# A change to a kernel

A Trainium2 kernel in raw Bass. Each change is traced through the code before it is run; then its result is given, and at the end why.

## The inputs

The reference program's inputs, by name, type and shape:

~~~text
L0_attn_x: float32 [16, 512, 128]
L0_attn_Wq: float32 [16, 64, 128]
L0_attn_bq: float32 [16, 64]
L0_attn_Wk: float32 [16, 64, 128]
L0_attn_bk: float32 [16, 64]
L0_attn_Wv: float32 [16, 64, 128]
L0_attn_bv: float32 [16, 64]
L0_attn_proj: float32 [1024, 128]
L0_ffn_W: float32 [128, 128]
L0_ffn_Wp: float32 [32, 128]
L0_ffn_bp: float32 [32]
L0_ffn_sim: float32 [32, 4]
L0_ffn_temp: float32 [1]
L0_ffn_Wd0: float32 [1, 128]
L0_ffn_Wu0: float32 [128, 1]
L0_ffn_Wd1: float32 [2, 128]
L0_ffn_Wu1: float32 [128, 2]
L0_ffn_Wd2: float32 [4, 128]
L0_ffn_Wu2: float32 [128, 4]
L0_ffn_Wd3: float32 [8, 128]
L0_ffn_Wu3: float32 [128, 8]
~~~

## The kernel

This version passes the check below. Parts that the changes do not touch are left out, as marked.

~~~python
from contextlib import ExitStack
import concourse.bass as bass
from concourse import mybir
F32 = mybir.dt.float32
F32R = mybir.dt.float32r
ALU = mybir.AluOpType
ACT = mybir.ActivationFunctionType
AX_X = mybir.AxisListType.X
P = 128
NBATCH, S, E = 16, 512, 128
H, DH = 16, 64
NPAIR = H // 2
NBLK = S // P
RANKS = (1, 2, 4, 8)
NEXP = len(RANKS)
RMAX = max(RANKS)
PROJ = 32
PARTS, PART = 3, NEXP * RMAX
GATED = PARTS * PART
NRD = PROJ + PART
LN_EPS = 1e-5
CLAMP_MAX = 4.605170185988092
L2_EPS = 1e-12
L2_EPS_SQ = 1e-24
INV_SCALE = 1.0 / DH ** 0.5
MASKED = -1e30
HUGE = 3e38
UNITS = NPAIR * NBLK
OCT = 8
NOCT = H // OCT
OCT_PAIRS = OCT // 2
OCT_STEPS = OCT_PAIRS * NBLK
ROWS = S // H
LAG_T = 3
LAG_PV = (9, 9)
LAG_Z = 10
LAG_OUT = ((27, 31, 35, 39), (25, 27, 31, 35))
NROT = 4
JOBS = {}
LEAD = {"k": NBLK, "q": NBLK + 1}
for _p in range(NPAIR):
    for _kind in LEAD:
        JOBS[(NBLK * _p - LEAD[_kind]) % UNITS] = (_kind, _p)
JOBS[5] = ("router", 0)
JOBS[25] = ("xt", 0)
JOBS[26] = ("gated", 0)
V_STEPS = (29, 30, 2, 6, 10, 14, 18, 21)
for _n, _s in enumerate(V_STEPS):
    JOBS[_s] = ("v", _n)
AHEAD = (25, 27, 28, 29, 30, 31)
MOVED_STEPS = sorted(_s for _s in JOBS if JOBS[_s][0] in LEAD)
KEY_AHEAD = max(_s for _s in JOBS if JOBS[_s][0] == "k")
COPIES = {"q": 4, "k": 4}
HI_KINDS = ("q", "k", "xt")
STEP_ROUTER, STEP_GATED = 5, 26
STEP_EVAC, STEP_BASE, STEP_OUT, STEP_FINAL, STEP_LORA = 20, 23, 22, 23, 29
STEPS_STATS, STEP_AGGR, STEP_VAR = (15, 19), 20, 21
STEP_XRES = 28
STEP_PRODUCTS, STEP_UNORM, STEP_EXPERTS = 8, 12, 17
R_CHAIN = 14
R_FIRST = 23
def bank_of(s):
    return s % 2
def count_jobs(s, kinds=None):
    jobs = [j for j in JOBS if bank_of(j) == bank_of(s) and (kinds is None or JOBS[j][0] in kinds)]
    return len([j for j in jobs if j in AHEAD]) + len([j for j in jobs if j <= s]), len(jobs)
class Counts:
    def __init__(self, eng, b):
        self.eng, self.b, self.base = eng, b, {}
    def at(self, per_batch, k):
        if isinstance(self.b, int):
            return self.b * per_batch + k
        if per_batch not in self.base:
            self.base[per_batch] = self.eng.snap(self.b * per_batch)
        return self.base[per_batch] + k if k else self.base[per_batch]
    def fixed(self, value):
        if not isinstance(value, int):
            self.eng.compute_val(value)
        return value
    def head(self, s, h):
        return self.at(2 * UNITS, 2 * s + h + 1)
    def unit(self, s):
        return self.at(UNITS, s + 1)
    def values(self, p, h):
        return self.at(H, 2 * p + h + 1)
    def pair(self, p):
        return self.at(NPAIR, p + 1)
    def moved(self, p):
        per_pair = 16 * (COPIES["q"] + COPIES["k"])
        return self.at(per_pair * NPAIR // 2, per_pair * (p // 2 + 1))
    def oct(self, o):
        return self.at(NOCT, o + 1)
    def job(self, s, back=0):
        n, per_batch = count_jobs(s)
        return self.at(per_batch, n - back * per_batch)
    def hi(self, s, back=0):
        n, per_batch = count_jobs(s, HI_KINDS)
        return self.at(per_batch, n - back * per_batch)
def due(s, lag, every, first, tail):
    n, rest = divmod(s - lag, every)
    return None if rest or (first and n < 0) or (tail and n >= 0) else n
def wait(eng, semaphore, value):
    if not isinstance(value, int) or value > 0:
        eng.wait_ge(semaphore, value)
def own(h):
    return slice(DH * h, DH * h + DH)
def other(h):
    return own(1 - h)
def width(s):
    return P * (s % NBLK + 1)
def build(nc, x, Wq, bq, Wk, bk, Wv, bv, proj, W, Wp, bp, sim, temp, Wd, Wu, out):
    with ExitStack() as ctx:
        def sb(name, shape, dt=F32):
            return ctx.enter_context(nc.sbuf_tensor(name, shape, dt))
        def psum(name):
            return ctx.enter_context(nc.psum_tensor(name, [P, S], F32))
        def sem(name):
            return ctx.enter_context(nc.semaphore(name))
# ... lines 119 to 122 left out
        jobp = [psum(f"jobp{n}") for n in range(2)]
# ... lines 124 to 158 left out
        xt = sb("xt", [P, S])
        xt_hi = sb("xt_hi", [P, S], F32R)
        xt_lo = sb("xt_lo", [P, S], F32R)
        xq_hi = sb("xq_hi", [P, S], F32R)
        xq_lo = sb("xq_lo", [P, S], F32R)
# ... lines 164 to 193 left out
        gated = sb("gated", [P, NBLK, PART])
# ... lines 195 to 226 left out
        ln_chain = sem("ln_chain")
        var_ready = sem("var_ready")
        rstd_ready = sem("rstd_ready")
        xn_ready = sem("xn_ready")
        s_ready = sem("s_ready")
        sm_ready = sem("sm_ready")
        p_ready = sem("p_ready")
        r_ready = sem("r_ready")
        pn_ready = sem("pn_ready")
        t_ready = sem("t_ready")
        pt_ready = [sem(f"pt_ready{h}") for h in range(2)]
        pv_ready = sem("pv_ready")
        z_hi_ready = sem("z_hi_ready")
        z_ready = sem("z_ready")
        o_ready = sem("o_ready")
        y_copied = sem("y_copied")
        y_ready = sem("y_ready")
        final_ready = sem("final_ready")
        job_ready = [sem(f"job_ready{n}") for n in range(2)]
        job_hi = [sem(f"job_hi{n}") for n in range(2)]
        job_done = [sem(f"job_done{n}") for n in range(2)]
        ln_centred = sem("ln_centred")
        products_ready = sem("products_ready")
        unorm_ready = sem("unorm_ready")
        unorm_clamped = sem("unorm_clamped")
        unorm_root = sem("unorm_root")
        lg_ready = sem("lg_ready")
        lg_exp = sem("lg_exp")
        gated_ready = sem("gated_ready")
        r_chain = sem("r_chain")
        def z_views(p):
            both = zp[:].rearrange("p (r c) -> p c r", c=NPAIR)
            o, n = p // OCT_PAIRS % 2, p % OCT_PAIRS
            high, low = (z[:, o, :, 2 * n:2 * n + 2, :].rearrange("p c h r -> p c (h r)") for z in (z_hi, z_lo))
            return high, both, low
        def evens_first(t):
            return t.rearrange("p (i q t) -> p i t q", q=P // 2, t=2)
        def by_parity(t):
            return t.rearrange("p (i t q) -> p i t q", q=P // 2, t=2)
        block = ctx.enter_context(nc.Block())
        n_small = 3 + 2 * NEXP
        @block.sync
        def _(sp):
            def tok(t):
                return t.rearrange("(n p) e -> p n e", p=P)
            sp.dma_start(xin[:], tok(x[0])).then_inc(xin_loaded, 16)
            def load_weights(n, w):
                sp.dma_start(w_in[n], w.rearrange("(c a) d e -> (a d) c e", a=2)).then_inc(w_loaded[n], 16)
# ... lines 275 to 295 left out
            def rows(t, b):
                if isinstance(b, int):
                    return tok(t[b])
                return t[bass.ds(b, 1), :, :].rearrange("o (n p) e -> p (o n) e", p=P)
            def move(c, s):
                kind, n = JOBS[s]
                bank, moved = bank_of(s), qk_moved[n % 2]
                sp.wait_ge(job_hi[bank], c.hi(s))
                for h in range(2):
                    if kind == "q":
# ... lines 306 to 311 left out
                if kind == "q":
                    sp.wait_ge(job_done[bank], c.job(s))
                    for h in range(2):
                        sp.dma_start(q_parts[other(h), h, n % 2, :].bitcast(F32),
                                     q_lo[own(h), n % 2, :].bitcast(F32)).then_inc(moved, 16)
            def batch(b):
                c = Counts(sp, b)
                first, last = b == 0 if isinstance(b, int) else False, b is last_batch
                if not last:
                    sp.wait_ge(xn_ready, c.at(1, 1))
                    sp.dma_start(xin[:], rows(x, b + 1)).then_inc(xin_loaded, 16)
                for s in MOVED_STEPS:
                    if s < STEP_FINAL:
                        move(c, s)
                if not first:
                    sp.wait_ge(final_ready, c.at(1, 0))
                    sp.dma_start(rows(out, b - 1), osb[:]).then_inc(out_stored, 16)
                for s in MOVED_STEPS:
                    if s >= STEP_FINAL and not (last and s in AHEAD):
                        move(c, s)
                    if s == STEP_XRES:
                        if not first:
                            sp.wait_ge(out_stored, c.at(16, 0))
                        sp.dma_start(xres[:], rows(x, b)).then_inc(xres_loaded, 16)
            last_batch = NBATCH - 1
            for s in MOVED_STEPS:
                if s in AHEAD:
                    move(Counts(sp, -1), s)
            batch(0)
            for b in range(1, last_batch):
# ... lines 342 to 347 left out
        def _(pool):
# ... lines 349 to 354 left out
            nc.gpsimd.memset(small_in[:, 1:3, :], 0.0).then_inc(zeroed, 1)
            nc.gpsimd.memset(bv_rows, 0.0).then_inc(zeroed, 1)
            nc.gpsimd.memset(k_low[:].bitcast(F32), 0.0).then_inc(zeroed, 1)
            nc.gpsimd.memset(token_heads, 1.0).then_inc(zeroed, 1)
            nc.gpsimd.memset(late_rows[:], -1.0).then_inc(zeroed, 1)
            for e in range(NEXP):
                nc.gpsimd.memset(ramp[:, :, e:e + 1], float(NEXP - e)).then_inc(zeroed, 1)
            pool.wait_ge(zeroed, 11 + NEXP)
            nc.gpsimd.affine_select(out=ident[:], in_=ident[:], compare_op=ALU.not_equal, fill=1.0,
                                    base=0, pattern=[[-1, P]], channel_multiplier=1).then_inc(consts_ready, 1)
            for odd in range(2):
                pool.wait_ge(consts_ready, 1 + odd)
                diagonal = mask[64 * odd:64 * odd + 64, S - P:S]
                nc.gpsimd.affine_select(out=diagonal, in_=diagonal, compare_op=ALU.is_ge, fill=MASKED,
                                        base=odd, pattern=[[-1, P]], channel_multiplier=2).then_inc(consts_ready, 1)
            def layernorm(c):
                pool.wait_ge(var_ready, c.at(1, 2))
                nc.gpsimd.tensor_tensor(rstd[:], var_eps[:], power[:, 0, :], ALU.pow).then_inc(rstd_ready, 1)
                nc.gpsimd.tensor_tensor(xn[:], xin[:], meanvar[:, :, 0:1].to_broadcast([P, NBLK, E]), ALU.subtract)\
                    .then_inc(ln_centred, 1)
                pool.wait_ge(ln_centred, c.at(1, 2))
                pool.wait_ge(rstd_ready, c.at(1, 2))
                nc.gpsimd.tensor_tensor(xn[:], xn[:], rstd[:].unsqueeze(2).to_broadcast([P, NBLK, E]), ALU.mult)\
                    .then_inc(xn_ready, 1)
            pool.wait_ge(consts_ready, 3)
            layernorm(Counts(pool, -1))
            def rows_from(tile, step, base):
                nc.gpsimd.affine_select(out=tile, in_=tile, compare_op=ALU.is_ge, fill=0.0, base=base,
                                        pattern=[[step, tile.shape[1]]], channel_multiplier=-ROWS * step)\
                    .then_inc(heads_marked, 1)
            rows_from(token_heads, 1, ROWS * GATED)
            pool.wait_ge(heads_marked, 1)
            rows_from(token_heads, -1, ROWS - 1 - ROWS * GATED)
            nc.gpsimd.affine_select(out=late_rows[:], in_=late_rows[:], compare_op=ALU.is_ge, fill=0.0,
                                    base=-(GATED + H), pattern=[[0, 1]], channel_multiplier=1).then_inc(heads_marked, 1)
            pool.wait_ge(heads_marked, 2)
            nc.gpsimd.tensor_tensor(gated_t[:], token_heads[:, 0:S], token_heads[:, S:2 * S], ALU.add)\
                .then_inc(heads_marked, 1)
            pool.wait_ge(heads_marked, 4)
            def pad_low_keys(c, s, setup=False):
                n = JOBS[s][1]
                made = c.fixed(c.job(s))
                scaled = 0 if setup else c.fixed(c.head(s, 1))
                pool.wait_ge(zeroed, 11 + NEXP)
                if not setup:
                    pool.wait_ge(pn_ready, scaled)
                pool.wait_ge(job_done[bank_of(s)], made)
                for h in range(2):
                    nc.gpsimd.tensor_copy(k_low[own(h), h, n % 2, :], k_lo[own(h), :].bitcast(F32))\
                        .then_inc(low_padded, 1)
                pool.wait_ge(low_padded, c.values(n + (NPAIR if s in AHEAD else 0), 1))
            pad_low_keys(Counts(pool, -1), KEY_AHEAD, setup=True)
            pool.wait_ge(proj_loaded, 16)
            nc.gpsimd.tensor_copy(proj_hi[:], projs).then_inc(proj_split, 1)
            pool.wait_ge(proj_split, 1)
            nc.gpsimd.tensor_tensor(proj_lo[:], projs, proj_hi[:].bitcast(F32), ALU.subtract).then_inc(proj_split, 1)
            pool.wait_ge(simsq_ready, 1)
            nc.gpsimd.tensor_tensor(sim_norm[:, 1, :], sim_norm[:, 0, :], power[:, 1, 0:NEXP], ALU.pow)\
                .then_inc(simnorm_ready, 1)
            def normalise(c, s):
                pool.wait_ge(r_ready, c.unit(s))
                for h in range(2):
                    part = prob[:, s % NROT, h, 0:width(s)]
                    scale = rden[:, s % NROT, h:h + 1].to_broadcast([P, width(s)])
                    nc.gpsimd.tensor_tensor(part, part, scale, ALU.mult).then_inc(pn_ready, 1)
            def batch(b, last):
                c = Counts(pool, b)
                for s in range(UNITS):
                    if s == STEP_UNORM:
                        squared = c.fixed(c.at(1, 1))
                        pool.wait_ge(consts_ready, 3)
                        pool.wait_ge(unorm_ready, squared)
                        nc.gpsimd.tensor_scalar(unorm[:, 1, :], unorm[:, 0, :], L2_EPS_SQ, None, ALU.max)\
                            .then_inc(unorm_clamped, 1)
                        pool.wait_ge(unorm_clamped, c.at(1, 1))
                        nc.gpsimd.tensor_tensor(unorm[:, 2, :], unorm[:, 1, :], power[:, 0, :], ALU.pow)\
                            .then_inc(unorm_root, 1)
                    if s == STEP_PRODUCTS:
                        pool.wait_ge(simn_ready, 1)
                        pool.wait_ge(job_done[bank_of(STEP_ROUTER)], c.job(STEP_ROUTER))
                        nc.gpsimd.tensor_tensor(usq[:], u[:], u[:], ALU.mult)
                        nc.gpsimd.tensor_tensor(uprod[:], u[:].unsqueeze(2).to_broadcast([P, NBLK, NEXP, PROJ]),
                                                simn[:].unsqueeze(1).to_broadcast([P, NBLK, NEXP, PROJ]), ALU.mult)\
                            .then_inc(products_ready, 1)
                    normalise(c, s)
                    if s in JOBS and JOBS[s][0] == "k" and not (last and s in AHEAD):
                        pad_low_keys(c, s)
                    if s == STEP_VAR and not last:
                        layernorm(c)
            batch(0, False)
            for b in range(1, NBATCH - 1):
                batch(b, False)
            batch(NBATCH - 1, True)
        @block.scalar
        def _(act):
            def weights(n):
                for bank in (2 * n, 2 * n + 1):
                    act.wait_ge(wbank_ready, bank + 1)
                    nc.scalar.activation(w_hi[n][:, S * (bank % 2):S * (bank % 2) + S], weight_banks[bank][:], ACT.Copy)\
                        .then_inc(w_hi_ready, 1)
            def job(c, s, back=0):
                kind, n = JOBS[s]
                bank = bank_of(s)
                if kind not in HI_KINDS and kind != "v":
                    return
                act.wait_ge(job_ready[bank], c.job(s, back))
                if kind == "v":
                    nc.scalar.activation(v_sb[:, n % NBLK, S * (n // NBLK):S * (n // NBLK) + S], jobp[bank][:], ACT.Copy,
                                         scale=INV_SCALE).then_inc(job_done[bank], 1)
                    return
                if kind == "xt":
                    nc.scalar.activation(xt_hi[:], jobp[bank][:], ACT.Copy)
                    nc.scalar.activation(by_parity(xq_hi[:]), evens_first(jobp[bank][:]), ACT.Copy)
                    nc.scalar.activation(xt[:], jobp[bank][:], ACT.Copy).then_inc(job_hi[bank], 1)
                elif kind == "k":
                    nc.scalar.activation(k_hi[:], jobp[bank][:], ACT.Identity,
                                         bias=bqk[:, NPAIR + n:NPAIR + n + 1]).then_inc(job_hi[bank], 1)
                else:
                    nc.scalar.activation(q_hi[:, n % 2, :], jobp[bank][:], ACT.Identity,
                                         bias=bqk[:, n:n + 1]).then_inc(job_hi[bank], 1)
            def evacuate_z(c, p):
                act.wait_ge(pv_ready, c.values(p, 1))
                if p % OCT_PAIRS == 0:
                    wait(act, o_ready, c.oct(p // OCT_PAIRS - 2))
                nc.scalar.activation(*z_views(p)[0:2], ACT.Copy).then_inc(z_hi_ready, 1)
            def evacuate_sum(c):
                act.wait_ge(o_ready, c.at(NOCT, 0))
                nc.scalar.activation(y_t[:], outp[:], ACT.Copy).then_inc(y_copied, 1)
            def exponentials(c, s):
                for h in range(2):
                    act.wait_ge(sm_ready, c.head(s, h))
                    part = prob[:, s % NROT, h, 0:width(s)]
                    nc.scalar.activation(part, part, ACT.Exp,
                                         bias=nmax[:, s % NROT, h:h + 1], scale=-1.0,
                                         accum_out=den[:, s % NROT, h:h + 1]).then_inc(p_ready, 1)
            def evacuate_pt(c, s):
                act.wait_ge(t_ready, c.head(s, 0))
                i, p = s % NBLK, s // NBLK
                if i == 0:
                    wait(act, pv_ready, c.values(p - 2, 0))
                src = ptp[0][:, 0:width(s)].rearrange("p (j q) -> p j q", q=P)
                nc.scalar.activation(pt[:, p % 2, 0, 0:i + 1, P * i:P * i + P], src, ACT.Copy)\
                    .then_inc(pt_ready[0], 1)
            weights(0)
            weights(1)
            act.wait_ge(bqk_ready, 1)
            for s in AHEAD:
                job(Counts(act, -1), s)
                if JOBS[s][0] == "xt":
                    weights(2)
                if JOBS[s][0] == "k":
                    act.wait_ge(temp_ready, 1)
                    nc.scalar.activation(gate_scale[:], temp_c[:], ACT.Exp).then_inc(gate_scale_ready, 1)
            def step(c, s, first=False, last=False, tail=False):
                p = due(s, LAG_Z, NBLK, first, tail)
                if p is not None:
                    evacuate_z(c, p)
                if not tail:
                    if s - 1 in JOBS and not (last and s - 1 in AHEAD):
                        job(c, s - 1)
                    if s == 0 and not first:
                        job(c, UNITS - 1, back=1)
                    if s == STEP_EXPERTS:
                        act.wait_ge(lg_ready, c.at(1, 1))
                        nc.scalar.activation(lg[:, 3, :, :], lg[:, 2, :, :], ACT.Exp).then_inc(lg_exp, 1)
                unit = due(s, LAG_T, 1, first, tail)
                if unit is not None:
                    evacuate_pt(c, unit)
                if not tail:
                    exponentials(c, s)
                if s == STEP_EVAC and not first:
                    evacuate_sum(c)
            def batch(b, first, last):
                c = Counts(act, b)
                for s in range(UNITS):
                    step(c, s, first, last)
            batch(0, True, False)
            for b in range(1, NBATCH - 1):
                batch(b, False, False)
            batch(NBATCH - 1, False, True)
            c = Counts(act, NBATCH)
            for s in range(STEP_EVAC + 1):
                step(c, s, tail=True)
        @block.vector
        def _(dve):
            def statistics(c, half):
                dve.wait_ge(xin_loaded, c.at(16, 32))
                for n in range(2 * half, 2 * half + 2):
                    last = nc.vector.bn_stats(stats[:, n, :], xin[:, n, :])
                if half == 1:
                    last.then_inc(ln_chain, 1)
            def aggregates(c):
                dve.wait_ge(ln_chain, c.at(2, 3))
                nc.vector.memset(eps[:], LN_EPS)
                for n in range(NBLK):
                    last = nc.vector.bn_aggr(meanvar[:, n, :], stats[:, n, :])
                last.then_inc(ln_chain, 1)
            def variances(c):
                dve.wait_ge(ln_chain, c.at(2, 4))
                nc.vector.tensor_tensor(var_eps[:], meanvar[:, :, 1], eps[:], ALU.add).then_inc(var_ready, 1)
            def job(c, s, back=0):
                kind, n = JOBS[s]
                bank = bank_of(s)
                src = jobp[bank]
                if kind == "v":
                    return
                if kind in HI_KINDS:
                    dve.wait_ge(job_hi[bank], c.hi(s, back))
                else:
                    dve.wait_ge(job_ready[bank], c.job(s, back))
                if kind == "k":
                    done = nc.vector.scalar_tensor_tensor(
                        out=k_lo[:], in0=src[:], scalar=bqk[:, NPAIR + n:NPAIR + n + 1],
                        in1=k_hi[:].bitcast(F32), op0=ALU.add, op1=ALU.subtract)
                elif kind == "q":
                    done = nc.vector.scalar_tensor_tensor(
                        out=q_lo[:, n % 2, :], in0=src[:], scalar=bqk[:, n:n + 1],
                        in1=q_hi[:, n % 2, :].bitcast(F32), op0=ALU.add, op1=ALU.subtract)
                elif kind == "xt":
                    nc.vector.tensor_tensor(xt_lo[:], src[:], xt_hi[:].bitcast(F32), ALU.subtract)
                    done = nc.vector.tensor_tensor(by_parity(xq_lo[:]), evens_first(src[:]),
                                                   by_parity(xq_hi[:].bitcast(F32)), ALU.subtract)
                elif kind == "router":
                    rd = src[:, 0:NBLK * NRD].rearrange("p (n r) -> p n r", r=NRD)
                    nc.vector.tensor_tensor(u[:], rd[:, :, 0:PROJ],
                                            bp_b[:].unsqueeze(1).to_broadcast([P, NBLK, PROJ]), ALU.add)
                    done = nc.vector.tensor_copy(dn[:], rd[:, :, PROJ:NRD])
                else:
                    done = nc.vector.tensor_copy(gated_t[0:GATED, :], src[0:GATED, :])
                done.then_inc(job_done[bank], 1)
            before = Counts(dve, -1)
            for half in range(2):
                statistics(before, half)
            aggregates(before)
            variances(before)
            links = [0]
            def link(ins):
                links[0] += 1
                ins.then_inc(setup_chain, 1)
                dve.wait_ge(setup_chain, links[0])
            def weights(n):
                for bank in (2 * n, 2 * n + 1):
                    dve.wait_ge(w_hi_ready, bank + 1)
                    cols = slice(S * (bank % 2), S * (bank % 2) + S)
                    nc.vector.tensor_tensor(w_lo[n][:, cols], weight_banks[bank][:], w_hi[n][:, cols].bitcast(F32),
                                            ALU.subtract).then_inc(w_lo_ready, 1)
            weights(0)
            dve.wait_ge(bqk_bank_ready, 1)
            nc.vector.tensor_copy(bqk[:], jobp[0][:, 0:2 * NPAIR]).then_inc(bqk_ready, 1)
            weights(1)
            for s in AHEAD:
                job(before, s)
                if JOBS[s][0] == "xt":
                    weights(2)
                    dve.wait_ge(sim_loaded, 32)
# ... lines 610 to 613 left out
            link(nc.vector.tensor_copy(up_parts[:, 1, :], up))
            nc.vector.tensor_tensor(up_parts[:, 2, :], up, up_parts[:, 0, :].bitcast(F32), ALU.subtract)\
                .then_inc(up_ready, 1)
            link(nc.vector.tensor_tensor(sim_sq[:], sim_b[:], sim_b[:], ALU.mult))
            nc.vector.tensor_reduce(sim_norm[:, 0, :], sim_sq[:].rearrange("p a b -> p b a"), AX_X, ALU.add)\
                .then_inc(simsq_ready, 1)
            def rest():
                dve.wait_ge(proj_split, 2)
                dve.wait_ge(small_bank_ready, 1)
                link(nc.vector.tensor_copy(wt_hi[:], zp[:, 0:P]))
                nc.vector.tensor_tensor(wt_lo[:], zp[:, 0:P], wt_hi[:].bitcast(F32), ALU.subtract).then_inc(small_ready, 1)
                nc.vector.tensor_copy(wrd[:], zp[:, P:P + NRD]).then_inc(small_ready, 1)
                nc.vector.tensor_copy(wut[0:GATED, :], zp[0:GATED, 2 * P:3 * P]).then_inc(small_ready, 1)
# ... lines 627 to 634 left out
            def value_bias():
                dve.wait_ge(bias_bank_ready, 1)
                dve.wait_ge(heads_marked, 4)
                link(nc.vector.tensor_copy(bias_hi[GATED:P, :], outp[GATED:P, 0:E]))
                link(nc.vector.scalar_tensor_tensor(
                    out=wut[GATED:P, :], in0=bias_hi[GATED:P, :].bitcast(F32), scalar=late_rows[GATED:P, 0:1],
                    in1=outp[GATED:P, 0:E], op0=ALU.mult, op1=ALU.add))
            def reciprocals(c, s):
                dve.wait_ge(p_ready, c.head(s, 1))
                nc.vector.reciprocal(rden[:, s % NROT, :], den[:, s % NROT, :]).then_inc(r_ready, 1)
            def maximum(c, s):
                cols = width(s)
                for h in range(2):
                    scored, turned = c.fixed(c.head(s, h)), c.fixed(c.head(s - NROT, h))
                    dve.wait_ge(consts_ready, 3)
                    dve.wait_ge(s_ready, scored)
                    wait(dve, t_ready, turned)
                    nc.vector.tensor_tensor_reduce(
                        out=prob[:, s % NROT, h, 0:cols], in0=scores[h][:, 0:cols], in1=mask[:, S - cols:S],
                        scale=-INV_SCALE, scalar=HUGE, op0=ALU.add, op1=ALU.min,
                        accum_out=nmax[:, s % NROT, h:h + 1]).then_inc(sm_ready, 1)
            def evacuate_pt(c, s):
                dve.wait_ge(t_ready, c.head(s, 1))
                i, p = s % NBLK, s // NBLK
                if i == 0:
                    wait(dve, pv_ready, c.values(p - 2, 1))
                src = ptp[1][:, 0:width(s)].rearrange("p (j q) -> p j q", q=P)
                nc.vector.tensor_copy(pt[:, p % 2, 1, 0:i + 1, P * i:P * i + P], src).then_inc(pt_ready[1], 1)
            def low_z(c, p):
                dve.wait_ge(z_hi_ready, c.pair(p))
                high, both, low = z_views(p)
                nc.vector.tensor_tensor(low, both, high.bitcast(F32), ALU.subtract).then_inc(z_ready, 1)
            def final(c):
                dve.wait_ge(y_ready, c.at(1, 0))
                dve.wait_ge(xres_loaded, c.at(16, 0))
                nc.vector.tensor_tensor(osb[:].rearrange("p n e -> p (n e)"), jobp[bank_of(STEP_OUT)][:],
                                        xres[:].rearrange("p n e -> p (n e)"), ALU.add).then_inc(final_ready, 1)
            def router(c, t):
                def prior(n):
                    dve.wait_ge(r_chain, c.at(R_CHAIN, n))
                def over_experts(m):
                    return m.unsqueeze(2).to_broadcast([P, NBLK, NEXP])
                t -= R_FIRST
                logits, shifted, exps, weights, chosen, ranked, first, routed = (lg[:, n, :, :] for n in range(1, 9))
                if t == 0:
                    dve.wait_ge(products_ready, c.at(1, 1))
                    nc.vector.tensor_reduce(unorm[:, 0, :], usq[:], AX_X, ALU.add).then_inc(unorm_ready, 1)
                    nc.vector.tensor_reduce(lg[:, 0, :, :], uprod[:], AX_X, ALU.add).then_inc(r_chain, 1)
                if t == 4:
                    dve.wait_ge(unorm_root, c.at(1, 1))
                    prior(1)
                    nc.vector.tensor_tensor(logits, lg[:, 0, :, :], over_experts(unorm[:, 2, :]), ALU.mult)\
                        .then_inc(r_chain, 1)
                if t == 5:
                    prior(2)
                    nc.vector.tensor_reduce(row[:, 0, :], logits, AX_X, ALU.max).then_inc(r_chain, 1)
                if t == 6:
                    prior(3)
                    nc.vector.tensor_tensor(shifted, logits, over_experts(row[:, 0, :]), ALU.subtract)\
                        .then_inc(lg_ready, 1)
                if t == 13:
                    dve.wait_ge(lg_exp, c.at(1, 1))
                    nc.vector.tensor_reduce(row[:, 1, :], exps, AX_X, ALU.add).then_inc(r_chain, 1)
                if t == 14:
                    prior(4)
                    nc.vector.reciprocal(row[:, 2, :], row[:, 1, :]).then_inc(r_chain, 1)
                if t == 15:
                    prior(5)
                    nc.vector.tensor_tensor(weights, exps, over_experts(row[:, 2, :]), ALU.mult).then_inc(r_chain, 1)
                if t == 16:
                    prior(6)
                    nc.vector.tensor_reduce(row[:, 3, :], weights, AX_X, ALU.max).then_inc(r_chain, 1)
# ... lines 707 to 723 left out
                if t == 22:
                    prior(12)
                    nc.vector.tensor_tensor(gated[:].rearrange("p n (e r) -> p n e r", r=RMAX),
                                            dn[:].rearrange("p n (e r) -> p n e r", r=RMAX),
                                            routed.unsqueeze(3).to_broadcast([P, NBLK, NEXP, RMAX]), ALU.mult)\
                        .then_inc(r_chain, 1)
                if t == 23:
                    prior(13)
                    nc.vector.tensor_copy(gated_parts[:, :, 0:PARTS:2, :],
                                          gated[:].unsqueeze(2).to_broadcast([P, NBLK, 2, PART])).then_inc(r_chain, 1)
                if t == 24:
                    prior(14)
                    nc.vector.tensor_tensor(gated_parts[:, :, 1, :], gated[:],
                                            gated_parts[:, :, 0, :].bitcast(F32), ALU.subtract)\
                        .then_inc(gated_ready, 1)
            def step(c, s, first=False, last=False, tail=False):
                if not tail:
                    maximum(c, s)
                    router(c, 2 * s)
# ... lines 743 to 765 left out
                router(c, 2 * s + 1)
            def batch(b, first, last):
                c = Counts(dve, b)
                for s in range(UNITS):
                    step(c, s, first, last)
                    if first and s == 1:
                        rest()
                    if first and s == 3:
                        value_bias()
# ... lines 775 to 782 left out
        def _(pe):
            def job(c, s):
                kind, n = JOBS[s]
                bank = bank_of(s)
                dst = jobp[bank]
                if s == STEP_OUT + 2:
                    wait(pe, final_ready, c.at(1, 0))
                wait(pe, job_done[bank], c.job(s) - 1)
                if kind in ("q", "k"):
                    w = 0 if kind == "q" else 1
                    cols = slice(P * n, P * n + P)
                    high, low = (xq_hi, xq_lo) if kind == "q" else (xt_hi, xt_lo)
                    for a, m in ((w_hi, high), (w_hi, low), (w_lo, high)):
                        done = nc.tensor.matmul(dst[:], a[w][:, cols], m[:], start=a is w_hi and m is high,
                                                stop=a is w_lo)
                elif kind == "v":
                    cols, keys = slice(S * (n // NBLK), S * (n // NBLK) + S), slice(P * (n % NBLK), P * (n % NBLK) + P)
                    for a, m in ((xt_hi, w_hi), (xt_hi, w_lo), (xt_lo, w_hi)):
                        done = nc.tensor.matmul(dst[:], a[:, keys], m[2][:, cols], start=a is xt_hi and m is w_hi,
                                                stop=a is xt_lo)
                elif kind == "xt":
                    pe.wait_ge(xn_ready, c.at(1, 2))
                    for i in range(NBLK):
                        done = nc.tensor.transpose(dst[:, P * i:P * i + P], xn[:, i, :], ident[:])
                elif kind == "router":
                    pe.wait_ge(small_ready, 3)
                    for i in range(NBLK):
                        done = nc.tensor.matmul(dst[:, NRD * i:NRD * i + NRD], xt[:, P * i:P * i + P], wrd[:],
                                                start=True, stop=True)
                else:
                    pe.wait_ge(gated_ready, c.at(1, 1))
                    for i in range(NBLK):
                        done = nc.tensor.transpose(dst[0:PARTS * PART, P * i:P * i + P],
                                                   gated_parts[:, i, :, :].rearrange("p a b -> p (a b)").bitcast(F32),
                                                   ident[:])
                done.then_inc(job_ready[bank], 1)
            def weights(n):
                pe.wait_ge(w_loaded[n], 16)
                for bank in (2 * n, 2 * n + 1):
                    for j in range(4):
                        last = nc.tensor.transpose(weight_banks[bank][:, P * j:P * j + P],
                                                   w_in[n][:, 4 * (bank % 2) + j, :], ident[:])
                    last.then_inc(wbank_ready, 1)
            pe.wait_ge(consts_ready, 1)
            weights(0)
# ... lines 828 to 843 left out
            def rest():
                pe.wait_ge(small_loaded, 16 * n_small)
                nc.tensor.transpose(zp[:, 0:P], small_in[:, 0, :], ident[:])
                nc.tensor.transpose(zp[:, P:P + NRD], small_in[0:NRD, 1, :], ident[0:NRD, 0:NRD])
                pe.wait_ge(bv_loaded, 64)
                nc.tensor.transpose(zp[:, 3 * P:4 * P], bv_rows, ident[:])
                pe.wait_ge(up_ready, 1)
                nc.tensor.transpose(zp[0:PARTS * PART, 2 * P:3 * P],
                                    up_parts[:].rearrange("p a b -> p (a b)").bitcast(F32), ident[:])\
                    .then_inc(small_bank_ready, 1)
            def value_bias():
                pe.wait_ge(small_ready, 4)
                pe.wait_ge(proj_loaded, 16)
                for n in range(NPAIR):
                    done = nc.tensor.matmul(outp[:, 0:E], bvt[:], projs[:, n, :], start=n == 0, stop=n == NPAIR - 1)
                done.then_inc(bias_bank_ready, 1)
            def score(c, s):
                i, p = s % NBLK, s // NBLK
                if i == 0:
                    pe.wait_ge(qk_moved[p % 2], c.moved(p))
                    pe.wait_ge(low_padded, c.values(p, 1))
                queries = slice(P * i, P * i + P)
                for h in range(2):
                    wait(pe, sm_ready, c.head(s - 1, h))
                    nc.tensor.matmul(scores[h][:, 0:width(s)], q_parts[:, h, p % 2, queries],
                                     k_twice[:, h, p % 2, 0:width(s)], start=True, stop=False)
                    nc.tensor.matmul(scores[h][:, 0:width(s)], q_parts[:, h, p % 2, queries],
                                     k_low[:, h, p % 2, 0:width(s)], start=False, stop=True).then_inc(s_ready, 1)
            def transpose(c, s):
                for h in range(2):
                    pe.wait_ge(pn_ready, c.head(s, h))
                    wait(pe, pt_ready[h], c.unit(s - 1))
                    for j in range(s % NBLK + 1):
                        done = nc.tensor.transpose(ptp[h][:, P * j:P * j + P], prob[:, s % NROT, h, P * j:P * j + P],
                                                   ident[:])
                    done.then_inc(t_ready, 1)
            def values(c, p, h):
                pe.wait_ge(pt_ready[h], c.unit(NBLK * p + NBLK - 1))
                if h == 0:
                    wait(pe, z_ready, c.pair(p - 1))
                if h == 0 and p in (0, NPAIR // 2):
                    for bank in range(2):
                        made = [js for js in V_STEPS[:4] if js not in AHEAD] if p == 0 else V_STEPS[4:]
                        made = [js for js in made if bank_of(js) == bank]
                        if made:
                            pe.wait_ge(job_done[bank], c.job(max(made)))
                col = DH * (2 * (p % NPAIR) + h)
                z0 = S // 2 * h
                for j in reversed(range(NBLK)):
                    for odd in range(2):
                        seen = pt[:, p % 2, h, j, :].rearrange("p (i t q) -> p i t q", t=2, q=P // 2)[:, j:, odd, :]
                        done = nc.tensor.matmul(zp[DH * odd:DH * odd + DH, z0 + P // 2 * j:z0 + S // 2],
                                                v_sb[:, j, col:col + DH], seen, start=j == NBLK - 1, stop=j == 0,
                                                skip_group_check=True)
                done.then_inc(pv_ready, 1)
            def project(c, o, quarter):
                pe.wait_ge(z_ready, c.pair(OCT_PAIRS * (o + 1) - 1))
                pe.wait_ge(proj_split, 2)
                cols = OCT * ROWS * (o % NOCT)
                for n in range(NPAIR // 4 * quarter, NPAIR // 4 * (quarter + 1)):
                    for a, m in ((proj_hi, z_hi), (proj_hi, z_lo), (proj_lo, z_hi)):
                        done = nc.tensor.matmul(outp[:, cols:cols + OCT * ROWS], a[:, n, :], m[:, o % 2, n, :, :],
                                                start=False, stop=False, skip_group_check=True)
                if quarter == 3:
                    done.then_inc(o_ready, 1)
            def base(c):
                wait(pe, y_copied, c.at(1, 0))
                for a, m in ((wt_hi, xt_hi), (wt_hi, xt_lo), (wt_lo, xt_hi)):
                    nc.tensor.matmul(outp[:], a[:], m[:], start=a is wt_hi and m is xt_hi, stop=False,
                                     skip_group_check=True)
            def lora(c):
                pe.wait_ge(job_done[bank_of(STEP_GATED)], c.job(STEP_GATED))
                nc.tensor.matmul(outp[:], wut[:], gated_t[:], start=False, stop=False, skip_group_check=True)
            def transpose_sum(c, tail):
                bank = bank_of(STEP_OUT)
                if not tail:
                    pe.wait_ge(job_done[bank], c.job(STEP_OUT))
                pe.wait_ge(y_copied, c.at(1, 0))
                for i in range(NBLK):
                    cols = slice(P * i, P * i + P)
                    done = nc.tensor.transpose(jobp[bank][:, cols], y_t[:, cols], ident[:])
                done.then_inc(y_ready, 1)
            def step(c, s, first=False, last=False, tail=False):
                if not tail:
                    score(c, s)
                unit = due(s, LAG_T, 1, first, tail)
                if unit is not None:
                    transpose(c, unit)
                for h in range(2):
                    p = due(s, LAG_PV[h], NBLK, first, tail)
                    if p is not None:
                        values(c, p, h)
                for o in range(NOCT):
                    for quarter in range(4):
                        n = due(s, OCT_STEPS * o + LAG_OUT[o][quarter], UNITS, first, tail)
                        if n is not None:
                            project(c, NOCT * n + o, quarter)
                if s == STEP_OUT and not first:
                    transpose_sum(c, tail)
                if tail:
                    return
                if s == STEP_BASE:
                    base(c)
                if s == STEP_LORA:
                    lora(c)
                if s in JOBS and not (last and s in AHEAD):
                    job(c, s)
            def batch(b, first, last):
                c = Counts(pe, b)
                for s in range(UNITS):
                    step(c, s, first, last)
                    if first and s == 0:
                        rest()
                    if first and s == 2:
                        value_bias()
            batch(0, True, False)
            for b in range(1, NBATCH - 1):
                batch(b, False, False)
            batch(NBATCH - 1, False, True)
            c = Counts(pe, NBATCH)
            for s in range(STEP_OUT + 1):
                step(c, s, tail=True)
_INS = ["x", "Wq", "bq", "Wk", "bk", "Wv", "bv", "proj"]
_FFN = ["W", "Wp", "bp", "sim", "temp"]
_NAMES = ([f"L0_attn_{n}" for n in _INS] + [f"L0_ffn_{n}" for n in _FFN]
          + [f"L0_ffn_Wd{n}" for n in range(NEXP)] + [f"L0_ffn_Wu{n}" for n in range(NEXP)])
def kernel(**inputs):
# ... lines 971 to 976 left out
    for name in _NAMES:
        a = _np.ascontiguousarray(inputs[name])
        arrays[f"in_{name}_dram"] = a
        args.append(nc.dram_tensor(f"in_{name}_dram", a.shape, _mybir.dt.from_np(a.dtype), kind="ExternalInput").ap())
    out = nc.dram_tensor("out_0_dram", (NBATCH, S, E), F32, kind="ExternalOutput").ap()
# ... lines 982 to 985 left out
~~~

## The check

Each version is built for the chip and then run in the instruction-level simulator with its race detector on. The run must end, and the outputs must be finite and agree with the reference within bounds. A version can fail by a data race, a semaphore race, a deadlock, NaN or inf, wrong values, a read of memory that it has not written, or a refusal by the build. The simulator fills memory that was never written with NaN and refuses most reads of bytes that still belong to an earlier tile.

## Change 1, to the kernel above

~~~diff
--- before.py
+++ after.py
@@ -41,10 +41,10 @@
 for _p in range(NPAIR):
     for _kind in LEAD:
         JOBS[(NBLK * _p - LEAD[_kind]) % UNITS] = (_kind, _p)
-JOBS[5] = ("router", 0)
+JOBS[1] = ("router", 0)
 JOBS[25] = ("xt", 0)
-JOBS[26] = ("gated", 0)
-V_STEPS = (29, 30, 2, 6, 10, 14, 18, 21)
+JOBS[17] = ("gated", 0)
+V_STEPS = (29, 30, 2, 6, 10, 14, 18, 22)
 for _n, _s in enumerate(V_STEPS):
     JOBS[_s] = ("v", _n)
 AHEAD = (25, 27, 28, 29, 30, 31)
@@ -52,13 +52,14 @@
 KEY_AHEAD = max(_s for _s in JOBS if JOBS[_s][0] == "k")
 COPIES = {"q": 4, "k": 4}
 HI_KINDS = ("q", "k", "xt")
-STEP_ROUTER, STEP_GATED = 5, 26
-STEP_EVAC, STEP_BASE, STEP_OUT, STEP_FINAL, STEP_LORA = 20, 23, 22, 23, 29
-STEPS_STATS, STEP_AGGR, STEP_VAR = (15, 19), 20, 21
+STEP_ROUTER, STEP_GATED = 1, 17
+STEP_EVAC, STEP_BASE, STEP_OUT, STEP_FINAL, STEP_LORA = 20, 24, 21, 21, 24
+STEPS_STATS, STEP_AGGR, STEP_VAR = (5, 9), 13, 17
+STEP_RSTD, STEP_CENTRE, STEP_SCALE = 18, 19, 21
 STEP_XRES = 28
-STEP_PRODUCTS, STEP_UNORM, STEP_EXPERTS = 8, 12, 17
+STEP_PRODUCTS, STEP_UNORM, STEP_EXPERTS = 3, 5, 9
 R_CHAIN = 14
-R_FIRST = 23
+R_FIRST = 8
 def bank_of(s):
     return s % 2
 def count_jobs(s, kinds=None):
@@ -243,6 +244,8 @@
         y_ready = sem("y_ready")
         final_ready = sem("final_ready")
         job_ready = [sem(f"job_ready{n}") for n in range(2)]
+        xt_ready = sem("xt_ready")
+        xq_hi_ready = sem("xq_hi_ready")
         job_hi = [sem(f"job_hi{n}") for n in range(2)]
         job_done = [sem(f"job_done{n}") for n in range(2)]
         ln_centred = sem("ln_centred")
@@ -367,17 +370,23 @@
                 diagonal = mask[64 * odd:64 * odd + 64, S - P:S]
                 nc.gpsimd.affine_select(out=diagonal, in_=diagonal, compare_op=ALU.is_ge, fill=MASKED,
                                         base=odd, pattern=[[-1, P]], channel_multiplier=2).then_inc(consts_ready, 1)
-            def layernorm(c):
+            def root(c):
                 pool.wait_ge(var_ready, c.at(1, 2))
                 nc.gpsimd.tensor_tensor(rstd[:], var_eps[:], power[:, 0, :], ALU.pow).then_inc(rstd_ready, 1)
+            def centre(c):
+                pool.wait_ge(var_ready, c.at(1, 2))
                 nc.gpsimd.tensor_tensor(xn[:], xin[:], meanvar[:, :, 0:1].to_broadcast([P, NBLK, E]), ALU.subtract)\
                     .then_inc(ln_centred, 1)
+            def scale_rows(c):
                 pool.wait_ge(ln_centred, c.at(1, 2))
                 pool.wait_ge(rstd_ready, c.at(1, 2))
                 nc.gpsimd.tensor_tensor(xn[:], xn[:], rstd[:].unsqueeze(2).to_broadcast([P, NBLK, E]), ALU.mult)\
                     .then_inc(xn_ready, 1)
             pool.wait_ge(consts_ready, 3)
-            layernorm(Counts(pool, -1))
+            before = Counts(pool, -1)
+            root(before)
+            centre(before)
+            scale_rows(before)
             def rows_from(tile, step, base):
                 nc.gpsimd.affine_select(out=tile, in_=tile, compare_op=ALU.is_ge, fill=0.0, base=base,
                                         pattern=[[step, tile.shape[1]]], channel_multiplier=-ROWS * step)\
@@ -439,8 +448,12 @@
                     normalise(c, s)
                     if s in JOBS and JOBS[s][0] == "k" and not (last and s in AHEAD):
                         pad_low_keys(c, s)
-                    if s == STEP_VAR and not last:
-                        layernorm(c)
+                    if s == STEP_RSTD and not last:
+                        root(c)
+                    if s == STEP_CENTRE and not last:
+                        centre(c)
+                    if s == STEP_SCALE and not last:
+                        scale_rows(c)
             batch(0, False)
             for b in range(1, NBATCH - 1):
                 batch(b, False)
@@ -463,9 +476,9 @@
                                          scale=INV_SCALE).then_inc(job_done[bank], 1)
                     return
                 if kind == "xt":
-                    nc.scalar.activation(xt_hi[:], jobp[bank][:], ACT.Copy)
-                    nc.scalar.activation(by_parity(xq_hi[:]), evens_first(jobp[bank][:]), ACT.Copy)
-                    nc.scalar.activation(xt[:], jobp[bank][:], ACT.Copy).then_inc(job_hi[bank], 1)
+                    nc.scalar.activation(xt[:], jobp[bank][:], ACT.Copy).then_inc(xt_ready, 1)
+                    nc.scalar.activation(by_parity(xq_hi[:]), evens_first(jobp[bank][:]), ACT.Copy).then_inc(xq_hi_ready, 1)
+                    nc.scalar.activation(xt_hi[:], jobp[bank][:], ACT.Copy).then_inc(job_hi[bank], 1)
                 elif kind == "k":
                     nc.scalar.activation(k_hi[:], jobp[bank][:], ACT.Identity,
                                          bias=bqk[:, NPAIR + n:NPAIR + n + 1]).then_inc(job_hi[bank], 1)
@@ -520,10 +533,10 @@
                 unit = due(s, LAG_T, 1, first, tail)
                 if unit is not None:
                     evacuate_pt(c, unit)
+                if s == STEP_EVAC and not first:
+                    evacuate_sum(c)
                 if not tail:
                     exponentials(c, s)
-                if s == STEP_EVAC and not first:
-                    evacuate_sum(c)
             def batch(b, first, last):
                 c = Counts(act, b)
                 for s in range(UNITS):
@@ -558,6 +571,11 @@
                 src = jobp[bank]
                 if kind == "v":
                     return
+                if kind == "xt":
+                    dve.wait_ge(xt_ready, c.at(1, 2))
+                    dve.wait_ge(xq_hi_ready, c.at(1, 2))
+                    nc.vector.tensor_tensor(by_parity(xq_lo[:]), evens_first(xt[:]),
+                                            by_parity(xq_hi[:].bitcast(F32)), ALU.subtract)
                 if kind in HI_KINDS:
                     dve.wait_ge(job_hi[bank], c.hi(s, back))
                 else:
@@ -571,9 +589,7 @@
                         out=q_lo[:, n % 2, :], in0=src[:], scalar=bqk[:, n:n + 1],
                         in1=q_hi[:, n % 2, :].bitcast(F32), op0=ALU.add, op1=ALU.subtract)
                 elif kind == "xt":
-                    nc.vector.tensor_tensor(xt_lo[:], src[:], xt_hi[:].bitcast(F32), ALU.subtract)
-                    done = nc.vector.tensor_tensor(by_parity(xq_lo[:]), evens_first(src[:]),
-                                                   by_parity(xq_hi[:].bitcast(F32)), ALU.subtract)
+                    done = nc.vector.tensor_tensor(xt_lo[:], xt[:], xt_hi[:].bitcast(F32), ALU.subtract)
                 elif kind == "router":
                     rd = src[:, 0:NBLK * NRD].rearrange("p (n r) -> p n r", r=NRD)
                     nc.vector.tensor_tensor(u[:], rd[:, :, 0:PROJ],
@@ -680,15 +696,15 @@
                     dve.wait_ge(products_ready, c.at(1, 1))
                     nc.vector.tensor_reduce(unorm[:, 0, :], usq[:], AX_X, ALU.add).then_inc(unorm_ready, 1)
                     nc.vector.tensor_reduce(lg[:, 0, :, :], uprod[:], AX_X, ALU.add).then_inc(r_chain, 1)
-                if t == 4:
+                if t == 6:
                     dve.wait_ge(unorm_root, c.at(1, 1))
                     prior(1)
                     nc.vector.tensor_tensor(logits, lg[:, 0, :, :], over_experts(unorm[:, 2, :]), ALU.mult)\
                         .then_inc(r_chain, 1)
-                if t == 5:
+                if t == 7:
                     prior(2)
                     nc.vector.tensor_reduce(row[:, 0, :], logits, AX_X, ALU.max).then_inc(r_chain, 1)
-                if t == 6:
+                if t == 8:
                     prior(3)
                     nc.vector.tensor_tensor(shifted, logits, over_experts(row[:, 0, :]), ALU.subtract)\
                         .then_inc(lg_ready, 1)
@@ -929,6 +945,10 @@
                 unit = due(s, LAG_T, 1, first, tail)
                 if unit is not None:
                     transpose(c, unit)
+                if not tail and s in JOBS and not (last and s in AHEAD):
+                    job(c, s)
+                if s == STEP_OUT and not first:
+                    transpose_sum(c, tail)
                 for h in range(2):
                     p = due(s, LAG_PV[h], NBLK, first, tail)
                     if p is not None:
@@ -938,16 +958,12 @@
                         n = due(s, OCT_STEPS * o + LAG_OUT[o][quarter], UNITS, first, tail)
                         if n is not None:
                             project(c, NOCT * n + o, quarter)
-                if s == STEP_OUT and not first:
-                    transpose_sum(c, tail)
                 if tail:
                     return
                 if s == STEP_BASE:
                     base(c)
                 if s == STEP_LORA:
                     lora(c)
-                if s in JOBS and not (last and s in AHEAD):
-                    job(c, s)
             def batch(b, first, last):
                 c = Counts(pe, b)
                 for s in range(UNITS):
~~~

### Trace

1. Hunks in order.
- Constants: router job 5→1, gated job 26→17, last v job 21→22. This touches `JOBS`, `jobp` banks and `count_jobs` values. OUT 22→21, FINAL 23→21, BASE 23→24, LORA 29→24, and statistics, variance, products, root and experts move earlier. `R_FIRST` goes 23→8.
- Two new semaphores, `xt_ready` and `xq_hi_ready`.
- Pool: `layernorm` splits into `root`, `centre`, `scale_rows` at steps 18, 19, 21 (`rstd`, `xn`).
- Scalar xt job: order xt, xq_hi, xt_hi, one increment each. `evacuate_sum` goes before `exponentials`.
- Vector xt job: reads `xt` instead of `jobp`, and `xq_lo` is written before the `job_hi` wait.
- Router sub-steps 4, 5, 6 become 6, 7, 8.
- Tensor step: `job` and `transpose_sum` move before `values` and `project`.

2. Job table. k sits at 28,0,4,...,24 and q at 27,31,3,7,...,23. Bank 0 holds 8 k plus v at 30,2,6,10,14,18,22: 15 jobs. Bank 1 holds 8 q, router 1, gated 17, xt 25, v 29: 12 jobs. No two jobs share a step. Bank 1 AHEAD jobs are 25,27,29,31. Job 1 counts 4+1=5 and waits `job_done[1]` at 12b+4, which job 31 supplies. Job 17 counts 10, job 19 counts 11, job 23 counts 12, and job 25 counts 13. The numbers run in issue order, so the waits match.

3. Does router job 1 in batch 0 deadlock on `pe.wait_ge(small_ready, 3)`? PE runs step 0, then `rest()`, which raises `small_bank_ready`, then step 1. Vector runs `rest()` after its step 1. Its step 1 needs `s_ready` for unit 1, and PE issues `score(c, 1)` before `job(c, 1)`. A cycle arises only if Vector's step 1 waits for job 1 itself. The step's middle is left out. However, Vector's `job` takes `back`, as Scalar's does for job 31 handled in the next batch's step 0. That argument fits a lag of at least one, with job 0 handled at step 1, and PE issued job 0 in step 0. `wt_lo`, `wrd`, `wut` then bring the count to 3. The printed lines show no cycle. `value_bias` on PE follows step 2 and needs `small_ready` 4, an increment in lines left out.

4. Is `xt` ready for the router matmuls at step 1? Scalar writes `xt` and increments `xt_ready`. Vector waits for it and later increments `job_done[1]`. PE waits 12b+4 on that bank, past the xt job. Ordered.

5. Counts of the new semaphores: setup b=-1 gives `c.at(1, 2)` = 1 after one xt job. Batch b gives b+2 after its step-25 job. The last batch skips job 25 on Scalar and PE through `last and s-1 in AHEAD` and its PE twin. Vector's corresponding guard is unseen.

6. Vector now writes `xq_lo` before `job_hi`. Can PE still be reading the old one? Its last reader is q at 23, issued before the xt transposes of 25. `xt_ready` follows Scalar's wait on `job_ready` from those transposes, and the Trainium skill states that matmuls complete in program order. That closes the overwrite of `xq_lo` and likewise of `xq_hi`, `xt` and `xt_hi`. `base` at 24 and v at 22 also read before 25. `xt_lo` waits for `xt_ready` and for `job_hi`, now attached to the xt_hi copy. All three produced tiles are covered.

7. Router times. Pool products at step 3 wait for job 1. Vector t=0 is 8=2·4, step 4. Pool's root is at the start of its step 5, after `normalise` of unit 4. Vector t=6 is 14, step 7, just after `maximum(7)`. Must reciprocals of unit 4 be issued before it? Their call is unseen. Previously the root at Pool step 12 needed unit 11, and Vector waited at 27, the end of step 13. The new wait allows reciprocals up to step 6, a lag of 2. Scalar makes exponentials(4) at its step 4, so a lag of 1 or 2 is feasible, but the line is not printed.

8. t=8 is 16, step 8, which raises `lg_ready`. Scalar uses it in step 9. t=13 is 21, end of step 10, waiting for `lg_exp`. Scalar reaches step 9 after exponentials(8), which need maximum(8) only. t=22,23,24 fall at steps 15, 15, 16, so `gated_ready` precedes PE job 17. The visible `r_chain` numbers are unchanged, so `prior(n)` values hold.

9. Layer norm. Vector statistics at 5 and 9 wait 16b+32 on `xin_loaded`. SP starts that load at the beginning of its batch b after `xn_ready` b+1, produced at Pool step 21 of batch b-1. `root` and `centre` each wait for `var_ready` b+2; `scale_rows` waits for both products. Could `centre` at 19 overwrite `xn` while PE transposes it? That read was at step 25 of batch b-1. Pool has since waited on `r_ready` of unit 19 in batch b, which goes back through Vector, Scalar and PE's later scores. Ordered. `meanvar`, rewritten by Vector about step 13, is behind `t_ready` of unit 9, itself behind Pool's increments after the old `centre`.

10. Output path. The last project of batch b-1 has lag 16+35=51, so step 19. Scalar step 20 waits `o_ready` 2b before exponentials(20). Does PE step 19 need exponentials(20)? It needs, among others, sm_ready of 18, pn_ready of 16, pt_ready of 15, z_ready of the previous batch's last pair, and `job_done[1]` through job 17: none depends on it. PE step 21 then has `y_copied`, and raises `y_ready`.

11. `jobp[1]` for the transposed sum: PE waits `c.job(21)`, count 11, so q at 19 has been read. The next bank-1 job is 23 = STEP_OUT+2, which waits `final_ready` b. The v job left step 21, so nothing lands between. SP stores before move(23), and move(23) comes after final, so SP and PE do not cross.

12. In the tail `transpose_sum` omits the `job_done` wait. Can q of step 23 in the last batch still be read in bank 1? `score` of pair 7 at step 28 waits `qk_moved`. The count it waits for includes q's low copies, which SP issues only after `sp.wait_ge(job_done[bank], c.job(s))`. Both readers of the bank are therefore finished. This path closes through SP instead of through `lora`.

13. `outp`: base at 24 has `start` on its first matmul and waits `y_copied` b. `lora` follows in the same step, waiting for gated count 10. The first project of the new batch is at 27. Accumulation is neither cleared later nor begun too early. The first batch's `wut` late rows precede Vector's gated increment, since `value_bias` ran after step 3.

14. Moved PE jobs against `values`: p=4 at step 25 waits `job_done[0]` for job 22 (2+12=14), which Scalar fills in its step 23. The old v columns for pairs 4 to 7 were last read at step 5, before job 10. Columns for pairs 0 to 3 are read until 21 and rewritten from 29. No hazard.

15. No fault is found in the printed lines. The riskiest access is the tail transpose into `jobp[1]`, closed by SP's `job_done` wait before q's low copies. The remaining doubt is Vector's unseen placement of jobs, reciprocals and `final` in its step. The forecast is a pass.

Verdict before the run: it passes the check (chance of passing: 86 in 100).

### Result

The version passed the check. It also gave the right result on a Trainium2 chip.

## Why change 1 passed

A near version failed with a data race:

~~~text
PsumBankConflict: PSUM bank conflict (core 0): DVE READ(jobp1) and the earlier Activation READ(jobp1) both use PSUM bank 7, partitions 0-31, and nothing orders them: the earlier instruction is Activation instruction #7 and engine DVE is only synchronized with Activation instructions through #5.
Prior Instruction I-4195 : ACT Activation out=[dt.float32@xt_set:[[512, 128], [1, 512]]] in=[dt.float32@jobp1_set:[[512, 128], [1, 512]], 0, 1, 0] func=ActivationFunctionType.Copy  update:S[job_hi1]++1
[cut]
~~~

From that version to this one:

~~~diff
--- before.py
+++ after.py
@@ -245,4 +245,5 @@
         final_ready = sem("final_ready")
         job_ready = [sem(f"job_ready{n}") for n in range(2)]
+        xt_ready = sem("xt_ready")
         xq_hi_ready = sem("xq_hi_ready")
         job_hi = [sem(f"job_hi{n}") for n in range(2)]
@@ -476,7 +477,7 @@
                     return
                 if kind == "xt":
+                    nc.scalar.activation(xt[:], jobp[bank][:], ACT.Copy).then_inc(xt_ready, 1)
                     nc.scalar.activation(by_parity(xq_hi[:]), evens_first(jobp[bank][:]), ACT.Copy).then_inc(xq_hi_ready, 1)
-                    nc.scalar.activation(xt_hi[:], jobp[bank][:], ACT.Copy)
-                    nc.scalar.activation(xt[:], jobp[bank][:], ACT.Copy).then_inc(job_hi[bank], 1)
+                    nc.scalar.activation(xt_hi[:], jobp[bank][:], ACT.Copy).then_inc(job_hi[bank], 1)
                 elif kind == "k":
                     nc.scalar.activation(k_hi[:], jobp[bank][:], ACT.Identity,
@@ -572,6 +573,7 @@
                     return
                 if kind == "xt":
+                    dve.wait_ge(xt_ready, c.at(1, 2))
                     dve.wait_ge(xq_hi_ready, c.at(1, 2))
-                    nc.vector.tensor_tensor(by_parity(xq_lo[:]), evens_first(src[:]),
+                    nc.vector.tensor_tensor(by_parity(xq_lo[:]), evens_first(xt[:]),
                                             by_parity(xq_hi[:].bitcast(F32)), ALU.subtract)
                 if kind in HI_KINDS:
@@ -588,5 +590,5 @@
                         in1=q_hi[:, n % 2, :].bitcast(F32), op0=ALU.add, op1=ALU.subtract)
                 elif kind == "xt":
-                    done = nc.vector.tensor_tensor(xt_lo[:], src[:], xt_hi[:].bitcast(F32), ALU.subtract)
+                    done = nc.vector.tensor_tensor(xt_lo[:], xt[:], xt_hi[:].bitcast(F32), ALU.subtract)
                 elif kind == "router":
                     rd = src[:, 0:NBLK * NRD].rearrange("p (n r) -> p n r", r=NRD)
~~~

The place most easily broken is the early `xq_lo` subtraction, which Vector now issues before `dve.wait_ge(job_hi[bank], c.hi(s, back))`. At that point Scalar may still be copying `jobp[1]` into `xt_hi`. It is safe because its inputs are `evens_first(xt[:])` and `xq_hi`, both in SBUF, and their writers are awaited through `xt_ready` and `xq_hi_ready`.

The near version waited only for `xq_hi_ready` and read `evens_first(src[:])`, that is, `jobp[1]`. Two Scalar reads of that bank followed the signalled copy. The message says Vector was synchronized through Activation #5, while #7, the printed copy into `xt`, read bank 7. Four weight copies followed by `xq_hi`, `xt_hi` and `xt` give exactly #5 to #7. The Vector instruction is cut off; it is likely the `xq_lo` subtraction, the only one of the job issued before the `job_hi` wait.

The deciding rule comes from the message and from the Trainium skill's PSUM page: two engines may not use one bank and quadrant unordered, reads against reads included. The original kernel kept both Vector reads behind `job_hi`, raised by the last Scalar copy. Here `job_hi` still follows the last Scalar read, and `job_done` follows `job_hi`, so PE's reuse of the bank is ordered too.

The trace in hindsight. The forecast was right. The deciding risk was only grazed: step 1 records that Vector "reads `xt` instead of `jobp`", and step 6 checks overwrites and produced tiles, but neither asks whether Vector and Scalar could read bank `jobp[1]` together. Step 15 names the tail transpose as riskiest, and the near run points to the early `xq_lo` instead. Steps 3, 5, 7 and part of 9 lean on Vector's left-out step: its job lag, the last-batch guard, the placement of reciprocals and the aggregates. The pass settles in the simulator that these neither deadlock nor race; the chip result was also right.

To carry over. When a Vector operation is moved ahead of the wait on Scalar's last copy from a PSUM bank, check whether any input is still in that bank, since two unordered reads by different engines conflict. If the input is an SBUF copy instead, check that a waited increment covers its writer.
